# A change to a kernel

A Trainium2 kernel in Tile for eight cores. Each change is traced through the code before it is run; then its result is given, and at the end why.

## The inputs

From the reference program:

~~~python
kernel_name = 'mk_conv_preact_d2_conv_nchw64_r2_238195'
~~~

The reference program's inputs, by name, type and shape, before any split over the cores:

~~~text
x: bfloat16 [4, 32, 128, 128]
L0_conv_W_in: bfloat16 [255, 32]
L0_conv_W_dw: bfloat16 [85, 1, 3, 3]
L0_conv_fft_weight: bfloat16 [85, 1, 1, 8, 5]
L0_conv_W_out: bfloat16 [32, 85]
L1_conv_W_in: bfloat16 [255, 32]
L1_conv_W_dw: bfloat16 [85, 1, 3, 3]
L1_conv_fft_weight: bfloat16 [85, 1, 1, 8, 5]
L1_conv_W_out: bfloat16 [32, 85]
~~~

## The kernel

This version passes the check below. Lines that stand in the diff are not repeated here, as marked.

~~~python
import numpy as np
# ... lines 2 to 18 stand in the diff
    rows, widx = [], []
    hh, ww = np.meshgrid(np.arange(8), np.arange(8), indexing="ij")
    for v in range(5):
        for u in range(8):
            if v in (0, 4):
                if u > 4:
                    continue
                ids = [(u, v)] if u in (0, 4) else [(u, v), (8 - u, v)]
            else:
                ids = [(u, v)]
            ph = 2 * np.pi * (u * hh + v * ww) / 8
            c, s = np.cos(ph), np.sin(ph)
            for b in ((c,) if (v in (0, 4) and u in (0, 4)) else (c, s)):
                rows.append((b / np.linalg.norm(b)).reshape(64))
                widx.append(ids)
    F = np.array(rows)
    assert F.shape == (64, 64) and np.allclose(F @ F.T, np.eye(64))
    S = np.zeros((40, 64))
    for f, ids in enumerate(widx):
        for (u, v) in ids:
            S[u * 5 + v, f] += 1.0 / len(ids)
    return F, S
def _consts():
    F, S = _dft()
    A = np.zeros((8, 2, 8, 2, 64))
    for p in range(2):
        A[:, p, :, p, :] = F.reshape(64, 8, 8).transpose(1, 2, 0)
    A = A.reshape(128, 128)
    cb = np.zeros((128, 512))
    cb[:, 0:128] = np.eye(128)
    cb[:, 128:256] = A
    cb[:, 256:384] = A.T
# ... lines 51 to 107 stand in the diff
            wdw = pool.tile([HID, 9], BF, name=f"wdw{l}")
            nc.scalar.dma_start(out=wdw[:], in_=W_dw[:, :, :, :].rearrange("o u a b -> o (u a b)"))
            wff = pool.tile([HID, 40], BF, name=f"wff{l}")
            nc.scalar.dma_start(out=wff[:], in_=W_ff[:, :, :, :, :].rearrange("o u t a b -> o (u t a b)"))
# ... lines 112 to 117 stand in the diff
                    in0=win[:, 0, :].unsqueeze(1).broadcast_to([HID, 3, DIM]),
                    in1=wdw[:, 3 * dy:3 * dy + 3].unsqueeze(2).broadcast_to([HID, 3, DIM]), op=ALU.mult)
# ... lines 120 to 308 stand in the diff
~~~

## The check

Each version is built for the chip and then run in the instruction-level simulator with its race detector on. The run must end, and the outputs must be finite and agree with the reference within bounds. A version can fail by a data race, a semaphore race, a deadlock, NaN or inf, wrong values, a read of memory that it has not written, or a refusal by the build. The simulator fills memory that was never written with NaN and refuses most reads of bytes that still belong to an earlier tile. Tile gives a tile its slot at its first write; tiles of one tag take their slots in the order in which the code first writes them, while other ready work may be reordered; a deadlock over slots is found when the kernel is built.

## Change 1, to the kernel above

~~~diff
--- before.py
+++ after.py
@@ -2,17 +2,20 @@
 import ml_dtypes
 import concourse.bass as bass
 import concourse.tile as tile
+from contextlib import ExitStack
 from concourse import mybir
 from concourse.libnrt import get_dma_mask_from_physical, logical_to_physical_core_id, PhysicalAddress
 BF = mybir.dt.bfloat16
 F32 = mybir.dt.float32
-ACT = mybir.ActivationFunctionType
+U32 = mybir.dt.uint32
+AF = mybir.ActivationFunctionType
 ALU = mybir.AluOpType
 HID, DIM = 85, 32
 BASE = 4
 L = BASE + 66 * 128 + 4
 GN_EPS = 1e-5
-SHIFT = (-1, 0, 1, 0)
+SHIFT = (-1, 0, 1)
+ORDER = (3, 0, 1, 2)
 def input_shard_spec():
     return {"x": (("core_a", "core_b"), None, None, None)}
 def _dft():
@@ -51,57 +54,73 @@
     cb[0:40, 384:448] = S
     cb[0:40, 448:512] = S
     k = np.arange(128)
-    comb = (k[:, None] % 32 == k[None, :] % 32).astype(np.float32)
-    return cb.astype(ml_dtypes.bfloat16), comb
-def _targets(arm):
+    cf = np.zeros((128, 132), np.float32)
+    cf[:, 0:128] = k[:, None] % 32 == k[None, :] % 32
+    cf[:, 128:132] = k[:, None] // 32 == np.arange(4)[None, :]
+    msk = np.zeros((8, 128, 2), np.float32)
+    for r in range(8):
+        msk[r, :, 0] = r % 2
+        msk[r, :, 1] = 1 - r % 2
+    return cb.astype(ml_dtypes.bfloat16), cf, msk
+def _peer(arm, r):
     me = arm.logical
-    base = me - me % 8
-    rank = me % 8
-    def to(r):
-        phys = logical_to_physical_core_id(base + r, arm.node_id_4)
-        pa = PhysicalAddress.from_phys(phys, node_id=arm.node_id_4)
-        return dict(pid=pa.pnc, routing_id=pa.rid,
-                    dma_engine_mask=get_dma_mask_from_physical(arm.pa.phys, phys))
-    return rank, to
+    phys = logical_to_physical_core_id(me - me % 8 + r, arm.node_id_4)
+    pa = PhysicalAddress.from_phys(phys, node_id=arm.node_id_4)
+    return dict(pid=pa.pnc, routing_id=pa.rid, dma_engine_mask=get_dma_mask_from_physical(arm.pa.phys, phys))
+def _engines(mask):
+    return bin(mask).count("1")
 def kernel(tc, ins, outs):
     nc = tc.nc
-    cb_np, comb_np = _consts()
+    cb_np, cf_np, msk_np = _consts()
     cb_d = nc.inline_tensor(cb_np, name="cb")
-    comb_d = nc.inline_tensor(comb_np, name="comb")
-    msk_np = np.zeros((8, 128, 2), np.float32)
-    for r in range(8):
-        msk_np[r, :, 0] = r % 2
-        msk_np[r, :, 1] = 1 - r % 2
+    cf_d = nc.inline_tensor(cf_np, name="cf")
     msk_d = nc.inline_tensor(msk_np, name="msk")
     x, out = ins["x"], outs[0]
     pid = nc.sync.partition_id()
     h = pid % 2
-    from contextlib import ExitStack
+    POOL = [mybir.EngineType.Pool]
+    GROUPS = [list(range(8))]
     with ExitStack() as es:
         pool = es.enter_context(tc.sbuf_pool(name="c", bufs=1))
         work = es.enter_context(tc.sbuf_pool(name="w", bufs=2))
-        psA = es.enter_context(tc.psum_pool(name="pa", bufs=1))
-        psB = es.enter_context(tc.psum_pool(name="pb", bufs=3))
-        psC = es.enter_context(tc.psum_pool(name="pc", bufs=2))
-        psD = es.enter_context(tc.psum_pool(name="pd", bufs=1))
-        XR = [pool.tile([128, L], BF, name=f"XR{l}") for l in range(2)]
-        XN = [pool.tile([128, 8, 66 * 16], BF, name=f"XN{l}") for l in range(2)]
-        xs = [pool.tile([128, 8, 256], BF, name=f"xs{i}") for i in range(3)]
-        xo = pool.tile([128, 8, 256], BF, name="xo")
+        psG = es.enter_context(tc.psum_pool(name="pg", bufs=1))
+        psV = es.enter_context(tc.psum_pool(name="pv", bufs=3))
+        psE = es.enter_context(tc.psum_pool(name="pe", bufs=1))
+        dram = es.enter_context(tc.tile_pool(name="d", bufs=1, space=bass.MemoryType.DRAM))
+        XC = [pool.tile([128, L], BF, name=f"XC{l}") for l in range(2)]
+        HX = [pool.tile([128, 2, 136], BF, name=f"HX{l}") for l in range(2)]
+        XS = [pool.tile([128, 4, 512], BF, name=f"XS{l}") for l in range(2)]
+        XH = [pool.tile([128, 4, 4, 128], BF, name=f"XH{l}") for l in range(2)]
+        XB0 = pool.tile([128, 4, 512], BF, name="XB0")
+        XB1 = pool.tile([128, 4, 512], BF, name="XB1")
+        xo = pool.tile([128, 2048], BF, name="xo")
+        X2 = pool.tile([128, 4, 512], BF, name="X2")
+        obuf = dram.tile([4, DIM, 128, 128], BF, name="obuf")
         cb = pool.tile([128, 512], BF, name="cbs")
-        comb = pool.tile([128, 128], F32, name="combs")
+        cf = pool.tile([128, 132], F32, name="cfs")
         msk = pool.tile([128, 2], F32, name="msks")
         half = x[0, :, bass.ds(h * 64, 64), :]
         other = x[0, :, bass.ds((1 - h) * 64, 64), :]
-        for k in range(8):
-            nc.sync.dma_start(out=xs[0][:, k, :], in_=half[:, 8 * k:8 * k + 8, :].rearrange("c (j r) w -> j c (r w)", j=4))
-            nc.sync.dma_start(out=xo[:, k, :], in_=other[:, 8 * k:8 * k + 8, :].rearrange("c (j r) w -> j c (r w)", j=4))
+        for j in range(4):
+            k2, hh = j // 2, j % 2
+            nc.sync.dma_start(out=XB0[32 * j:32 * j + 32, :, :].rearrange("c k (r w) -> c (k r) w", w=64),
+                              in_=half[:, 32 * k2:32 * k2 + 32, 64 * hh:64 * hh + 64])
+        nc.sync.dma_start(out=xo[:], in_=other.rearrange("c (q r) w -> q c (r w)", q=4))
         nc.scalar.dma_start(out=cb[:], in_=cb_d[:])
-        nc.scalar.dma_start(out=comb[:], in_=comb_d[:])
+        nc.scalar.dma_start(out=cf[:], in_=cf_d[:])
         nc.sync.dma_start(out=msk[:], in_=msk_d[bass.ds(pid, 1), :, :].rearrange("o p f -> (o p) f"))
+        for l in range(2):
+            nc.gpsimd.memset(HX[l][:].bitcast(U32), 0)
+            nc.gpsimd.memset(XC[l][96:128, :].bitcast(U32), 0)
+        for g in range(3):
+            d = BASE - SHIFT[g]
+            nc.sync.dma_start(out=XC[0][32 * g:32 * g + 32, d + 128:d + 65 * 128], in_=half.rearrange("c r w -> c (r w)"))
+        for g in range(3):
+            d = BASE - SHIFT[g]
+            nc.sync.dma_start(out=HX[0][32 * g:32 * g + 32, :, d:d + 128], in_=x[0, :, 63:65, :])
         I, A, AT, E = cb[:, 0:128], cb[:, 128:256], cb[:, 256:384], cb[0:40, 384:512]
-        Wc, Wf, Wg, Wo, Wr = [], [], [], [], []
-        for l in range(2):
+        comb, bdm = cf[:, 0:128], cf[:, 128:132]
+        def weights(l):
             W_in, W_dw, W_ff, W_out = (ins[f"L{l}_conv_{n}"] for n in ("W_in", "W_dw", "fft_weight", "W_out"))
             win = pool.tile([HID, 3, DIM], BF, name=f"win{l}")
             nc.scalar.dma_start(out=win[:], in_=W_in[:, :].rearrange("(t o) c -> o t c", t=3))
@@ -112,6 +131,7 @@
             wou = pool.tile([DIM, HID], BF, name=f"wou{l}")
             nc.scalar.dma_start(out=wou[:], in_=W_out[:, :])
             stg = pool.tile([HID, 5, 128], BF, name=f"stg{l}")
+            nc.gpsimd.memset(stg[:, 0:3, 96:128], 0.0)
             for dy in range(3):
                 nc.vector.tensor_tensor(
                     out=stg[:, dy, 0:96].rearrange("o (d c) -> o d c", d=3),
@@ -120,189 +140,230 @@
             for t in range(2):
                 nc.vector.tensor_copy(out=stg[:, 3 + t, :].rearrange("o (g c) -> o g c", g=4),
                                       in_=win[:, 1 + t, :].unsqueeze(1).broadcast_to([HID, 4, DIM]))
-            wc = pool.tile([96, 3, HID], BF, name=f"wc{l}")
-            pt = psA.tile([128, 2, 512], F32, name="tf")
+            r = {}
+            r["wc"] = pool.tile([128, 3, HID], F32, name=f"wc{l}")
+            pt = psV.tile([128, 512], F32, name="cv")
             for dy in range(3):
-                nc.tensor.matmul(pt[0:96, 0, HID * dy:HID * dy + HID], stg[:, dy, 0:96], I[0:HID, 0:HID], start=True, stop=True)
-            nc.vector.tensor_copy(out=wc[:], in_=pt[0:96, 0, 0:3 * HID].rearrange("p (d o) -> p d o", d=3))
-            wfg = pool.tile([128, 2, HID], BF, name=f"wfg{l}")
+                nc.tensor.matmul(pt[:, HID * dy:HID * dy + HID], stg[:, dy, :], I[0:HID, 0:HID], start=True, stop=True)
+            nc.scalar.activation(out=r["wc"][:], in_=pt[:, 0:3 * HID].rearrange("p (d o) -> p d o", d=3), func=AF.Copy)
+            pt = psV.tile([128, 512], F32, name="cv")
             for t in range(2):
-                nc.tensor.matmul(pt[:, 1, HID * t:HID * t + HID], stg[:, 3 + t, :], I[0:HID, 0:HID], start=True, stop=True)
-            nc.vector.tensor_copy(out=wfg[:], in_=pt[:, 1, 0:2 * HID].rearrange("p (d o) -> p d o", d=2))
-            wo = pool.tile([HID, DIM], BF, name=f"wo{l}")
-            pt = psA.tile([128, 2, 512], F32, name="tf")
-            nc.tensor.matmul(pt[0:HID, 0, 0:DIM], wou[:], I[0:DIM, 0:DIM], start=True, stop=True)
-            nc.vector.tensor_copy(out=wo[:], in_=pt[0:HID, 0, 0:DIM])
-            nc.tensor.matmul(pt[0:40, 1, 0:HID], wff[:], I[0:HID, 0:HID], start=True, stop=True)
+                nc.tensor.matmul(pt[:, HID * t:HID * t + HID], stg[:, 3 + t, :], I[0:HID, 0:HID], start=True, stop=True)
+            nc.tensor.matmul(pt[0:HID, 200:200 + DIM], wou[:], I[0:DIM, 0:DIM], start=True, stop=True)
+            nc.tensor.matmul(pt[0:40, 240:240 + HID], wff[:], I[0:HID, 0:HID], start=True, stop=True)
+            r["wf"] = pool.tile([128, 4, HID], F32, name=f"wf{l}")
+            nc.vector.tensor_tensor(out=r["wf"][:], in0=pt[:, 0:HID].unsqueeze(1).broadcast_to([128, 4, HID]),
+                                    in1=bdm.unsqueeze(2).broadcast_to([128, 4, HID]), op=ALU.mult)
+            r["wg"] = pool.tile([128, HID], F32, name=f"wg{l}")
+            nc.scalar.activation(out=r["wg"][:], in_=pt[:, HID:2 * HID], func=AF.Copy)
+            r["wo"] = pool.tile([HID, DIM], BF, name=f"wo{l}")
+            nc.vector.tensor_copy(out=r["wo"][:], in_=pt[0:HID, 200:200 + DIM])
             wft = pool.tile([40, HID], BF, name=f"wft{l}")
-            nc.vector.tensor_copy(out=wft[:], in_=pt[0:40, 1, 0:HID])
-            pt = psA.tile([128, 2, 512], F32, name="tf")
-            nc.tensor.matmul(pt[:, 0, 0:HID], E, wft[:], start=True, stop=True)
-            wr = pool.tile([128, HID], F32, name=f"wr{l}")
-            nc.vector.tensor_copy(out=wr[:], in_=pt[:, 0, 0:HID])
-            Wc.append(wc); Wf.append(wfg[:, 0, :]); Wg.append(wfg[:, 1, :]); Wo.append(wo); Wr.append(wr)
-        halfexp = pool.tile([128, 1], F32, name="hexp")
-        nc.gpsimd.memset(halfexp[:], -0.5)
-        def stats_to_affine(l, sums, n):
-            ps = psD.tile([128, 256], F32, name="wo")
-            nc.tensor.matmul(ps[:, 0:2], comb[:], sums[:], start=True, stop=True)
-            return ps
-        def finish_affine(l, tot, inv_n):
-            m = pool.tile([128, 2], F32, name=f"mm{l}")
-            nc.vector.tensor_scalar(out=m[:], in0=tot, scalar1=inv_n, scalar2=None, op0=ALU.mult)
-            v = pool.tile([128, 1], F32, name=f"vv{l}")
-            nc.vector.tensor_tensor(out=v[:], in0=m[:, 0:1], in1=m[:, 0:1], op=ALU.mult)
-            nc.vector.tensor_tensor(out=v[:], in0=m[:, 1:2], in1=v[:], op=ALU.subtract)
-            nc.vector.tensor_scalar(out=v[:], in0=v[:], scalar1=0.0, scalar2=GN_EPS, op0=ALU.max, op1=ALU.add)
-            s = pool.tile([128, 1], F32, name=f"sc{l}")
-            nc.gpsimd.tensor_tensor(out=s[:], in0=v[:], in1=halfexp[:], op=ALU.pow)
-            b = pool.tile([128, 1], F32, name=f"bi{l}")
-            nc.vector.scalar_tensor_tensor(out=b[:], in0=m[:, 0:1], scalar=-1.0, in1=s[:], op0=ALU.mult, op1=ALU.mult)
-            sb = pool.tile([128, 4], F32, name=f"sb{l}")
-            for i in range(2):
-                nc.vector.tensor_tensor(out=sb[:, i:i + 1], in0=s[:], in1=msk[:, i:i + 1], op=ALU.mult)
-                nc.vector.tensor_tensor(out=sb[:, 2 + i:3 + i], in0=b[:], in1=msk[:, i:i + 1], op=ALU.mult)
-            return s, b, sb
-        def normalise(l, s, b, sb):
-            def seg(r0, r1, s_, b_):
-                sl = slice(BASE + 128 * r0, BASE + 128 * r1)
-                v = XN[l][:, :, :].rearrange("p s (r w) -> p r s w", w=16)
-                nc.vector.tensor_scalar(out=v[:, r0:r1], in0=XR[l][:, sl].rearrange("p (r s w) -> p r s w", s=8, w=16),
-                                        scalar1=s_, scalar2=b_, op0=ALU.mult, op1=ALU.add)
-                nc.gpsimd.memset(v[0:32, r0:r1, 0, 0:1], 0.0)
-                nc.gpsimd.memset(v[64:96, r0:r1, 7, 15:16], 0.0)
-            seg(0, 1, sb[:, 0:1], sb[:, 2:3])
-            for k in range(8):
-                seg(1 + 8 * k, 9 + 8 * k, s[:], b[:])
-            seg(65, 66, sb[:, 1:2], sb[:, 3:4])
+            nc.vector.tensor_copy(out=wft[:], in_=pt[0:40, 240:240 + HID])
+            pt = psV.tile([128, 512], F32, name="cv")
+            nc.tensor.matmul(pt[:, 0:HID], E, wft[:], start=True, stop=True)
+            r["wr"] = pool.tile([128, HID], F32, name=f"wr{l}")
+            nc.scalar.activation(out=r["wr"][:], in_=pt[:, 0:HID], func=AF.Copy)
+            r["dc"] = pool.tile([HID, 1], F32, name=f"dc{l}")
+            nc.vector.tensor_copy(out=r["dc"][:], in_=wff[:, 0:1])
+            return r
+        mhalf = pool.tile([128, 1], F32, name="mhalf")
+        nc.gpsimd.memset(mhalf[:], -0.5)
         def mean_ex2(st, name):
             mv = pool.tile([128, 2], F32, name="mv" + name)
             nc.vector.bn_aggr(out=mv[:], in_=st[:].rearrange("p k s -> p (k s)"))
             sums = pool.tile([128, 2], F32, name="sm" + name)
             nc.vector.tensor_copy(out=sums[:, 0:1], in_=mv[:, 0:1])
-            sq = pool.tile([128, 1], F32, name="sq" + name)
-            nc.vector.tensor_tensor(out=sq[:], in0=mv[:, 0:1], in1=mv[:, 0:1], op=ALU.mult)
-            nc.vector.tensor_tensor(out=sums[:, 1:2], in0=mv[:, 1:2], in1=sq[:], op=ALU.add)
+            nc.vector.scalar_tensor_tensor(out=sums[:, 1:2], in0=mv[:, 0:1], scalar=mv[:, 0:1], in1=mv[:, 1:2], op0=ALU.mult, op1=ALU.add)
             return sums
-        for g in range(4):
-            eng = nc.sync
-            gp = slice(32 * g, 32 * g + 32)
-            d = BASE - SHIFT[g]
-            eng.dma_start(out=XR[0][gp, d + 128:d + 65 * 128], in_=half.rearrange("c r w -> c (r w)"))
-            eng.dma_start(out=XR[0][gp, d:d + 128], in_=x[0, :, 63, :])
-            eng.dma_start(out=XR[0][gp, d + 65 * 128:d + 66 * 128], in_=x[0, :, 64, :])
-        for l in range(2):
-            for (g0, lo, hi) in ((0, BASE, BASE + 1), (64, BASE + 66 * 128 - 1, BASE + 66 * 128)):
-                nc.gpsimd.memset(XR[l][g0:g0 + 32, lo:hi], 0.0)
+        def affine(l, w, sums, inv_n):
+            ps = psE.tile([128, 512], F32, name="e1")
+            for i, s_ in enumerate(sums):
+                nc.tensor.matmul(ps[:, 0:2], comb, s_[:], start=(i == 0), stop=(i == len(sums) - 1))
+            m = pool.tile([128, 2], F32, name=f"mm{l}")
+            nc.vector.tensor_scalar(out=m[:], in0=ps[:, 0:2], scalar1=inv_n, scalar2=None, op0=ALU.mult)
+            v = pool.tile([128, 2], F32, name=f"vv{l}")
+            nc.vector.scalar_tensor_tensor(out=v[:, 0:1], in0=m[:, 0:1], scalar=m[:, 0:1], in1=m[:, 1:2], op0=ALU.mult, op1=ALU.subtract)
+            nc.vector.tensor_scalar(out=v[:, 1:2], in0=v[:, 0:1], scalar1=-1.0, scalar2=0.0, op0=ALU.mult, op1=ALU.max)
+            nc.vector.tensor_scalar(out=v[:, 1:2], in0=v[:, 1:2], scalar1=GN_EPS, scalar2=None, op0=ALU.add)
+            s = pool.tile([128, 1], F32, name=f"sc{l}")
+            nc.gpsimd.tensor_tensor(out=s[:], in0=v[:, 1:2], in1=mhalf[:], op=ALU.pow)
+            wf = pool.tile([128, 4, HID], BF, name=f"wfe{l}")
+            nc.vector.tensor_scalar(out=wf[:], in0=w["wf"][:], scalar1=s[:], scalar2=None, op0=ALU.mult)
+            wg = pool.tile([128, HID], BF, name=f"wge{l}")
+            nc.scalar.activation(out=wg[:], in_=w["wg"][:], func=AF.Copy, scale=s[:])
+            wc = pool.tile([128, 3, HID], BF, name=f"wce{l}")
+            nc.scalar.activation(out=wc[:], in_=w["wc"][:], func=AF.Copy, scale=s[:])
+            mm = pool.tile([128, 2], F32, name=f"mp{l}")
+            nc.vector.tensor_tensor(out=mm[:], in0=m[:, 0:1].broadcast_to([128, 2]), in1=msk[:], op=ALU.mult)
+            for i, slot in ((0, 0), (1, 65)):
+                nc.vector.tensor_scalar(out=XC[l][0:96, BASE + 128 * slot:BASE + 128 * slot + 128], in0=HX[l][0:96, i, BASE:BASE + 128],
+                                        scalar1=msk[0:96, i:i + 1], scalar2=mm[0:96, 1 - i:2 - i], op0=ALU.mult, op1=ALU.add)
+            xv = XC[l][:, BASE:BASE + 66 * 128].rearrange("p (r w) -> p r w", w=128)
+            for p0, c0 in ((0, 0), (64, 127)):
+                nc.vector.tensor_scalar(out=xv[p0:p0 + 32, :, c0:c0 + 1], in0=xv[p0:p0 + 32, :, c0:c0 + 1], scalar1=0.0,
+                                        scalar2=m[p0:p0 + 32, 0:1], op0=ALU.mult, op1=ALU.add)
+            mhl = pool.tile([128, 2], BF, name=f"mhl{l}")
+            nc.vector.tensor_copy(out=mhl[:, 0:1], in_=m[:, 0:1])
+            nc.vector.tensor_tensor(out=mhl[:, 1:2], in0=m[:, 0:1], in1=mhl[:, 0:1], op=ALU.subtract)
+            pb = psE.tile([128, 512], F32, name="e1")
+            nc.tensor.matmul(pb[0:HID, 0:2], wg[0:32, :], mhl[0:32, :], start=True, stop=True)
+            nc.tensor.matmul(pb[0:HID, 2:4], wf[0:32, 0, :], mhl[0:32, :], start=True, stop=True)
+            for dy in range(3):
+                nc.tensor.matmul(pb[0:HID, 4:6], wc[:, dy, :], mhl[:], start=(dy == 0), stop=(dy == 2))
+            bb = pool.tile([HID, 6], F32, name=f"bb{l}")
+            nc.vector.tensor_scalar(out=bb[:], in0=pb[0:HID, 0:6], scalar1=-1.0, scalar2=None, op0=ALU.mult)
+            b3 = pool.tile([HID, 3], F32, name=f"b3{l}")
+            nc.vector.tensor_tensor(out=b3[:], in0=bb[:].rearrange("p (a b) -> p a b", b=2)[:, :, 0],
+                                    in1=bb[:].rearrange("p (a b) -> p a b", b=2)[:, :, 1], op=ALU.add)
+            bc = pool.tile([HID, 1], F32, name=f"bc{l}")
+            nc.vector.scalar_tensor_tensor(out=bc[:], in0=b3[:, 1:2], scalar=w["dc"][:], in1=b3[:, 2:3], op0=ALU.mult, op1=ALU.add)
+            return dict(w, wfe=wf, wge=wg, wce=wc, bg=b3[:, 0:1], bc=bc)
+        def transform(l, kk):
+            p0 = psV.tile([128, 512], F32, name="cv")
+            for s in range(4):
+                nc.tensor.matmul(p0[:, 128 * s:128 * s + 128], XS[l][:, kk, 128 * s:128 * s + 128], I, start=True, stop=True)
+            xt = work.tile([128, 4, 128], BF, name="xt")
+            nc.scalar.activation(out=xt[:].rearrange("p s n -> p (s n)"), in_=p0[:], func=AF.Copy)
+            p1 = psV.tile([128, 512], F32, name="cv")
+            for s in range(4):
+                nc.tensor.matmul(p1[:, 128 * s:128 * s + 128], xt[:, s, :], A, start=True, stop=True)
+            nc.scalar.activation(out=XH[l][:, kk].rearrange("p s n -> p (s n)"), in_=p1[:], func=AF.Copy)
+        def mix(l, w, kk):
+            v2 = work.tile([128, 4, 4, HID], BF, name="v2")
+            for s in range(4):
+                pt = psE.tile([128, 512], F32, name="e1")
+                nc.tensor.matmul(pt[:, 0:4 * HID], XH[l][:, kk, s, :], w["wfe"][:].rearrange("p j o -> p (j o)"), start=True, stop=True)
+                nc.vector.tensor_tensor(out=v2[:, s], in0=pt[:, 0:4 * HID].rearrange("p (j o) -> p j o", j=4),
+                                        in1=w["wr"][:].unsqueeze(1).broadcast_to([128, 4, HID]), op=ALU.mult)
+            return v2
+        def gate(l, w, kk):
+            gt = psG.tile([128, 4, 512], F32, name="gt")
+            for j in range(4):
+                nc.tensor.matmul(gt[0:HID, j, :], w["wge"][32 * j:32 * j + 32, :], XS[l][32 * j:32 * j + 32, kk, :],
+                                 start=True, stop=True, tile_position=(32 * j, 0))
+            ge = work.tile([HID, 4, 512], BF, name="ge")
+            for i in range(2):
+                nc.scalar.activation(out=ge[:, 2 * i:2 * i + 2, :], in_=gt[0:HID, 2 * i:2 * i + 2, :], func=AF.Gelu, bias=w["bg"])
+            return ge
+        def conv(l, w, kk, v2, ge):
+            xv = XC[l][:, BASE:BASE + 66 * 128].rearrange("p (r s w) -> p s r w", s=8, w=16)
+            fu = work.tile([HID, 4, 512], BF, name="fu")
+            for j in range(4):
+                k, hh = 4 * (j // 2) + kk, j % 2
+                cv = psV.tile([128, 512], F32, name="cv")
+                cvv = cv[0:HID, :].rearrange("p (s r w) -> p s r w", s=4, w=16)
+                for dy in range(3):
+                    nc.tensor.matmul(cvv, w["wce"][:, dy, :], xv[:, 4 * hh:4 * hh + 4, 8 * k + dy:8 * k + dy + 8, :],
+                                     start=(dy == 0), stop=False)
+                for s in range(4):
+                    nc.tensor.matmul(cv[0:HID, 128 * s:128 * s + 128], v2[:, s, j, :], AT, start=False, stop=(s == 3))
+                nc.vector.scalar_tensor_tensor(out=fu[:, j, :], in0=cv[0:HID, :], scalar=w["bc"][:], in1=ge[:, j, :], op0=ALU.add, op1=ALU.mult)
+            return fu
+        st1 = pool.tile([128, 4, 6], F32, name="st1")
+        def finish0(w, kk, fu):
+            po = psV.tile([128, 512], F32, name="cv")
+            for j in range(4):
+                nc.tensor.matmul(po[32 * j:32 * j + 32, :], w["wo"][:], fu[:, j, :], start=True, stop=True, tile_position=(0, 32 * j))
+            nc.vector.tensor_tensor(out=XS[1][:, kk, :], in0=po[:], in1=XS[0][:, kk, :], op=ALU.add)
+            nc.gpsimd.tensor_copy(out=XB1[:, kk, :].rearrange("p (r s w) -> p s r w", s=4, w=16),
+                                  in_=XS[1][:, kk, :].rearrange("p (s r w) -> p s r w", s=4, w=16))
+            nc.vector.bn_stats(out=st1[:, kk, :], in_=XS[1][:, kk, :])
+            for j in range(4):
+                k2, hh = j // 2, j % 2
+                for g in range(3):
+                    d = BASE - SHIFT[g]
+                    row = 1 + 32 * k2 + 8 * kk
+                    dst = XC[1][32 * g:32 * g + 32, d:d + 66 * 128].rearrange("p (r w) -> p r w", w=128) if d + 66 * 128 <= L else None
+                    nc.sync.dma_start(out=dst[:, row:row + 8, 64 * hh:64 * hh + 64],
+                                      in_=XB1[32 * j:32 * j + 32, kk, :].rearrange("p (r w) -> p r w", w=64))
+        def finish1(w, kk, fu):
+            po = psV.tile([128, 512], F32, name="cv")
+            for j in range(4):
+                k2, rh = j // 2, j % 2
+                nc.tensor.matmul(po[32 * j:32 * j + 32, :].rearrange("p (r s w) -> p r s w", r=4, s=8), w["wo"][:],
+                                 fu[:, 2 * k2:2 * k2 + 2, :].rearrange("p h (s r w) -> p r (h s) w", s=4, w=16)[:, 4 * rh:4 * rh + 4],
+                                 start=True, stop=False, tile_position=(0, 32 * j))
+                for hh in range(2):
+                    jj = 2 * k2 + hh
+                    nc.tensor.matmul(po[32 * j:32 * j + 32, :].rearrange("p (r h s w) -> p r h s w", r=4, h=2, s=4)[:, :, hh],
+                                     I[:, 32 * jj:32 * jj + 32],
+                                     XS[1][:, kk, :].rearrange("p (s r w) -> p r s w", s=4, w=16)[:, 4 * rh:4 * rh + 4],
+                                     start=False, stop=(hh == 1), tile_position=(0, 32 * j))
+            nc.scalar.activation(out=X2[:, kk, :], in_=po[:], func=AF.Copy)
+        w0 = weights(0)
         st0 = pool.tile([128, 8, 6], F32, name="st0")
-        for k in range(4):
-            nc.vector.bn_stats(out=st0[:, k, :], in_=xs[0][:, 2 * k:2 * k + 2, :].rearrange("p a b -> p (a b)"))
-            nc.vector.bn_stats(out=st0[:, 4 + k, :], in_=xo[:, 2 * k:2 * k + 2, :].rearrange("p a b -> p (a b)"))
-        sums0 = mean_ex2(st0, "0")
-        ps = stats_to_affine(0, sums0, 4)
-        aff = finish_affine(0, ps[:, 0:2], 0.25)
-        normalise(0, *aff)
-        st1 = pool.tile([128, 8, 6], F32, name="st1")
-        dram = es.enter_context(tc.tile_pool(name="d", bufs=1, space=bass.MemoryType.DRAM))
-        xd = [dram.tile([32, 1024], BF, name=f"xd{k}")[:] for k in range(8)]
-        def layer(l):
-            xn = XN[l]
-            for k in range(8):
-                pt = psA.tile([128, 2, 512], F32, name="tf")
-                for p in range(8):
-                    g, s = (1, 3)[p % 2], p // 2
-                    gp = slice(32 * g, 32 * g + 32)
-                    nc.tensor.matmul(pt[:, p % 2, HID * s:HID * s + HID],
-                                     xn[gp, p, 128 * k + 16:128 * k + 144],
-                                     Wf[l][gp, :], start=True, stop=True, tile_position=(32 * g, 0))
-                v1 = work.tile([128, 2, 4 * HID], BF, name="v1")
-                nc.scalar.activation(out=v1[:], in_=pt[:, :, 0:4 * HID], func=ACT.Copy)
-                pt = psA.tile([128, 2, 512], F32, name="tf")
-                for i in range(2):
-                    nc.tensor.matmul(pt[:, i, 0:4 * HID], A, v1[:, i, :], start=True, stop=True)
-                v2 = work.tile([128, 2, 4, HID], BF, name="v2")
-                nc.vector.tensor_tensor(out=v2[:], in0=pt[:, :, 0:4 * HID].rearrange("p b (s o) -> p b s o", s=4),
-                                        in1=Wr[l][:].unsqueeze(1).unsqueeze(1).broadcast_to([128, 2, 4, HID]), op=ALU.mult)
-                fu = work.tile([HID, 2, 512], BF, name="fu")
+        for kk in range(4):
+            nc.vector.bn_stats(out=st0[:, kk, :], in_=XB0[:, kk, :])
+        for kk in ORDER:
+            nc.gpsimd.tensor_copy(out=XS[0][:, kk, :].rearrange("p (s r w) -> p s r w", s=4, w=16),
+                                  in_=XB0[:, kk, :].rearrange("p (r s w) -> p s r w", s=4, w=16))
+        for kk in range(4):
+            nc.vector.bn_stats(out=st0[:, 4 + kk, :], in_=xo[:, 512 * kk:512 * kk + 512])
+        for kk in ORDER:
+            transform(0, kk)
+        w0 = affine(0, w0, [mean_ex2(st0, "0")], 0.25)
+        def layer(l, w, finish):
+            prev = None
+            for kk in ORDER:
+                ge = gate(l, w, kk)
+                v2 = mix(l, w, kk)
+                fu = conv(l, w, kk, v2, ge)
+                finish(w, kk, fu)
+                if l == 0:
+                    if prev is not None:
+                        transform(1, prev)
+                    prev = kk
+            if l == 0:
+                transform(1, prev)
+        layer(0, w0, finish0)
+        w1 = weights(1)
+        sums1 = mean_ex2(st1, "1")
+        sxr = pool.tile([128, 2], F32, name="sxr")
+        hx = HX[1]
+        with tc.collective(replica_groups=GROUPS, shared_outs=[sxr[:], hx[:]], sems=2, stream="pair") as cc:
+            for arm in tc.SwitchCoreId(POOL):
+                rank = arm.logical % 8
+                t = _peer(arm, rank ^ 1)
+                n = _engines(t["dma_engine_mask"])
+                kk, k2, r, slot = (3, 1, 7, 0) if rank % 2 == 0 else (0, 0, 0, 1)
                 for hh in range(2):
-                    gt = psC.tile([HID, 512], F32, name="gt")
-                    g = (1, 3)[hh]
-                    gp = slice(32 * g, 32 * g + 32)
-                    nc.tensor.matmul(gt[:].rearrange("p (s w) -> p s w", w=128), Wg[l][gp, :],
-                                     xn[gp, 4 * hh:4 * hh + 4, 128 * k + 16:128 * k + 144], start=True, stop=True, tile_position=(32 * g, 0))
-                    ge = work.tile([HID, 512], BF, name="ge")
-                    nc.scalar.activation(out=ge[:], in_=gt[:], func=ACT.Gelu)
-                    cv = psB.tile([HID, 512], F32, name="cv")
-                    cvv = cv[:].rearrange("p (s w) -> p s w", w=128)
-                    for dy in range(3):
-                        nc.tensor.matmul(cvv, Wc[l][:, dy, :], xn[0:96, 4 * hh:4 * hh + 4, 128 * k + 16 * dy:128 * k + 16 * dy + 128],
-                                         start=(dy == 0), stop=False)
-                    for pp in range(4):
-                        p = 4 * hh + pp
-                        nc.tensor.matmul(cvv[:, pp, :], v2[:, p % 2, p // 2, :], AT, start=False, stop=(pp == 3))
-                    nc.vector.tensor_tensor(out=fu[:, hh, :], in0=cv[:], in1=ge[:], op=ALU.mult)
-                po = psD.tile([128, 256], F32, name="wo")
-                for j in range(4):
-                    nc.tensor.matmul(po[32 * j:32 * j + 32, :].rearrange("p (r s w) -> p r s w", r=2, s=8), Wo[l][:],
-                                     fu[:].rearrange("p h (s r w) -> p r (h s) w", s=4, w=16)[:, 2 * j:2 * j + 2],
-                                     start=True, stop=True, tile_position=(0, 32 * j))
-                nc.vector.tensor_tensor(out=xs[l + 1][:, k, :], in0=po[:], in1=xs[l][:, k, :], op=ALU.add)
-                if l == 0:
-                    nc.vector.bn_stats(out=st1[:, k, :], in_=xs[1][:, k, :])
-                    nc.sync.dma_start(out=xd[k].rearrange("c (j n) -> j c n", j=4), in_=xs[1][:, k, :])
-                    for g in range(4):
-                        d = BASE - SHIFT[g] + 128 * (1 + 8 * k)
-                        nc.sync.dma_start(out=XR[1][32 * g:32 * g + 32, d:d + 1024], in_=xd[k])
-        layer(0)
-        sums1 = mean_ex2(st1, "1")
-        ps = stats_to_affine(1, sums1, 4)
-        sx = pool.tile([128, 2], F32, name="sx")
-        sxr = pool.tile([128, 2], F32, name="sxr")
-        nc.vector.tensor_copy(out=sx[:], in_=ps[:, 0:2])
-        ed = pool.tile([32, 2, 128], BF, name="ed")
-        edr = pool.tile([32, 2, 128], BF, name="edr")
-        nc.sync.dma_start(out=ed[:, 0, :], in_=xs[1][96:128, 7, 128:256])
-        nc.sync.dma_start(out=ed[:, 1, :], in_=xs[1][0:32, 0, 0:128])
-        groups = [list(range(8))]
-        with tc.collective(replica_groups=groups, shared_outs=[sxr[:], edr[:]], sems=2, stream="pair") as cc:
-            for arm in tc.SwitchCoreId([mybir.EngineType.Pool]):
-                rank, to = _targets(arm)
-                t = to(rank ^ 1)
-                n = bin(t["dma_engine_mask"]).count("1")
-                cc.remote_dma(edr[:], ed[:], remote_sem=cc.sems[0], **t)
-                cc.remote_dma(sxr[:], sx[:], remote_sem=cc.sems[1], **t)
-                cc.wait_inc(cc.sems[0], n, acquire=[edr[:]])
+                    j = 2 * k2 + hh
+                    for g in range(3):
+                        d = BASE - SHIFT[g] + 64 * hh
+                        cc.remote_dma(hx[32 * g:32 * g + 32, slot, d:d + 64], XB1[32 * j:32 * j + 32, kk, 64 * r:64 * r + 64],
+                                      remote_sem=cc.sems[0], **t)
+                cc.remote_dma(sxr[:], sums1[:], remote_sem=cc.sems[1], **t)
+                cc.wait_inc(cc.sems[0], 6 * n, acquire=[hx[:]])
                 cc.wait_inc(cc.sems[1], n, acquire=[sxr[:]])
-        nc.vector.tensor_tensor(out=sx[:], in0=sx[:], in1=sxr[:], op=ALU.add)
-        for g in range(4):
-            d = BASE - SHIFT[g]
-            nc.sync.dma_start(out=XR[1][32 * g:32 * g + 32, d:d + 128], in_=edr[:, 0, :])
-            nc.scalar.dma_start(out=XR[1][32 * g:32 * g + 32, d + 65 * 128:d + 66 * 128], in_=edr[:, 1, :])
-        aff = finish_affine(1, sx[:], 0.125)
-        normalise(1, *aff)
-        layer(1)
-        recv = pool.tile([128, 7, 8, 256], BF, name="recv")
-        def store(dst, r, k, src):
-            rows = slice(64 * (r % 2) + 8 * k, 64 * (r % 2) + 8 * k + 8)
-            dst.dma_start(out=out[r // 2, :, rows, :].rearrange("c (j r) w -> j c (r w)", j=4), in_=src)
-        for k in range(8):
-            store(nc.sync, 0, k, xs[2][:, k, :])
-        with tc.collective(replica_groups=groups, shared_outs=[recv[:]], sems=4, stream="gather") as cc:
-            for arm in tc.SwitchCoreId([mybir.EngineType.Pool]):
-                rank, to = _targets(arm)
+        w1 = affine(1, w1, [sums1, sxr], 0.125)
+        layer(1, w1, finish1)
+        def rows(b, hf, kk):
+            v = obuf[b].rearrange("c (f k g t r) w -> f g k t c (r w)", f=2, k=2, g=4, t=2)
+            return v[hf, kk]
+        with tc.collective(replica_groups=GROUPS, shared_outs=[obuf[:]], sems=4, stream="gather") as cc:
+            for arm in tc.SwitchCoreId(POOL):
+                rank = arm.logical % 8
                 if rank:
-                    t = to(0)
-                    for q in range(4):
-                        cc.remote_dma(recv[:, rank - 1, 2 * q:2 * q + 2, :], xs[2][:, 2 * q:2 * q + 2, :],
-                                      remote_sem=cc.sems[q], **t)
+                    t = _peer(arm, 0)
+                    for q, kk in enumerate(ORDER):
+                        cc.remote_dma(rows(rank // 2, rank % 2, kk), X2[:, kk, :], remote_sem=cc.sems[q], **t)
                 else:
-                    cc.wait_entry_barrier(synchronizes=[recv[:]])
+                    cc.wait_entry_barrier(synchronizes=[obuf[:]])
                     tot = 0
                     for r in range(1, 8):
                         src = logical_to_physical_core_id(arm.logical + r, arm.node_id_4)
-                        tot += bin(get_dma_mask_from_physical(src, arm.pa.phys)).count("1")
-                    for q in range(4):
-                        cc.wait_inc(cc.sems[q], tot, acquire=[recv[:, :, 2 * q:2 * q + 2, :]])
-                        for k in (2 * q, 2 * q + 1):
-                            for r in range(1, 8):
-                                store(nc.gpsimd, r, k, recv[:, r - 1, k, :])
+                        tot += _engines(get_dma_mask_from_physical(src, arm.pa.phys))
+                    for q, kk in enumerate(ORDER):
+                        for k2 in range(2):
+                            for rh in range(2):
+                                j = 2 * k2 + rh
+                                r0 = 32 * k2 + 8 * kk + 4 * rh
+                                nc.gpsimd.dma_start(out=out[0, :, r0:r0 + 4, :].rearrange("c r w -> c (r w)"), in_=X2[32 * j:32 * j + 32, kk, :])
+                    for q, kk in enumerate(ORDER):
+                        cc.wait_inc(cc.sems[q], tot, acquire=[obuf[:]])
+                        src = obuf[:].rearrange("b c (f g r) w -> (b c) f g (r w)", f=4, g=4)[:, :, kk, :]
+                        dst = out[:, :, :, :].rearrange("b c (f g r) w -> (b c) f g (r w)", f=4, g=4)[:, :, kk, :]
+                        nc.gpsimd.dma_start(out=dst[:, 2:4], in_=src[:, 2:4]) if False else None
+                        nc.gpsimd.dma_start(out=dst[0:32, 2:4], in_=src[0:32, 2:4])
+                        nc.gpsimd.dma_start(out=dst[32:128], in_=src[32:128])
~~~

### Trace

1. Hunks in order.
- Header: `SHIFT` shrinks to three entries; `ORDER = (3, 0, 1, 2)`; `ACT` becomes `AF`; `U32` is added.
- Constants: `cf` [128,132] carries the comb matrix and a block mask; `msk` moves; `_peer` and `_engines` replace `_targets`.
- Setup: PSUM pools pg, pv, pe; SBUF tiles `XC`, `HX`, `XS`, `XH`, `XB0`, `XB1`, `xo`, `X2`; DRAM `obuf`; new loads and memsets.
- Weights: a function with F32 copies, `stg` padded to 128 columns, PSUM tag "cv".
- Affine: the normalisation is folded into the weights, and pads are set to the mean inside `XC`.
- Layer: `transform`, `mix`, `gate`, `conv`, `finish0`, `finish1`.
- Collectives: six edge DMAs into `hx`, one of sums; the gather goes through `obuf`.

2. PSUM space. `gt` is [128,4,512] F32, four banks with bufs=1. "cv" is one bank times three. "e1" is one bank times one. The sum is 8, which is what the chip has. SBUF: `XC` takes 2 x 16912 bytes, the named activation tiles about 33 KiB, and the work tags about 24 KiB. The weights add a few KiB per layer. The total is far below 208 KiB, so space closes.

3. Slot deadlock? "cv" has three slots. `transform` takes `p0`, reads it into `xt`, then takes `p1`, which is read into `XH`. `conv` takes one per j and frees it by the `fu` write. "e1" has one slot; in `affine`, `ps` is last read by `m`, before `pb` is first written. In `mix`, each `pt` is read by the vector multiply before the next. No tile of these tags waits for a later one of its own tag, so this closes.

4. Row tiles in `gate`. `gt[0:HID, j, :]` with `tile_position=(32 * j, 0)` gives each row tile a whole 2 KiB bank j. The Trainium skill's PSUM page says writes from different row tiles into one bank collide; here the banks differ. Closed by the index `j` on the bank dimension.

5. Accumulation in `conv`. The `dy == 0` matmul starts over all 512 columns of `cv`; later ones, including the four `AT` pieces with `start=False`, add to columns whose bits are set. In `finish1` each j has its own 32-partition quadrant, so a start for j=1 does not clear j=0. Closed.

6. Who writes `XC[0]`, byte by byte? `BASE` = 4 and `L` = 4 + 8448 + 4 = 8456. The setup memset is `XC[l][96:128, :]`, so it covers partitions 96 to 127 only. The loads are `XC[0][32 * g:32 * g + 32, d + 128:d + 65 * 128]` with `d = BASE - SHIFT[g]`:
- g=0: d = 5, elements 133 to 8324 on partitions 0-31.
- g=1: d = 4, elements 132 to 8323 on partitions 32-63.
- g=2: d = 3, elements 131 to 8322 on partitions 64-95.

7. Then `affine` writes the two halo slots with `XC[l][0:96, BASE + 128 * slot:BASE + 128 * slot + 128]`. Slot 0 is elements 4 to 131 and slot 65 is 8324 to 8451. The union on partitions 0-31 is 4 to 131 and 133 to 8451: element 132 is missing. On partitions 64-95 it is 4 to 8322 and 8324 to 8451: element 8323 is missing. Partitions 32-63 have no hole.

8. Does anything read these two elements? The next lines are `for p0, c0 in ((0, 0), (64, 127))`, with `in0=xv[p0:p0 + 32, :, c0:c0 + 1]`, `scalar1=0.0` and a mean as `scalar2`. `xv` begins at `BASE` with rows of 128.
- First pass, p0=0, c0=0: row 0 reads element 4, row 1 reads 4 + 128 = 132, row 2 reads 260, and row 65 reads 8324. Row 1 is the hole.
- Second pass, p0=64, c0=127: row 0 reads 131, row 1 reads 259, row 64 reads 4 + 8192 + 127 = 8323, and row 65 reads 8451. Row 64 is the hole.

9. Could another writer cover them? `HX[0]` receives `d:d + 128`; for g=0 its last element is index 132, but `affine` copies only `BASE:BASE + 128`, so index 131 is the last. The removed code loaded row 63 to `d:d + 128` directly, which did reach 132 for g=0, and row 64 from `d + 65 * 128`, which for g=2 began at 8323. Those writes went with the old block. No other line writes `XC[0]` on partitions 0-95 before the read.

10. Does multiplying by 0.0 hide the contents? The simulator fills never-written memory with NaN. `XC` sits in a bufs=1 pool under a unique name, so its bytes do not belong to an earlier tile by the printed lines. The operation is NaN x 0.0 + mean, and NaN x 0.0 is NaN. The instruction stores NaN back into element 132 on partitions 0-31 and into 8323 on partitions 64-95, where the mean was intended.

11. Where does it go? `conv` uses all of `xv[:, 4 * hh:4 * hh + 4, 8 * k + dy:8 * k + dy + 8, :]` as moving operand. For kk=0, j=0, k=0, dy=1 the window includes row 1, column 0. Its column sum over 128 partitions becomes NaN in `cv`, then `fu`, `po` and `XS[1]`. `bn_stats` takes it into `st1`, the sums, and layer 1 entirely. It is not confined to one pixel.

12. Layer 1 has the same hole. `finish0` takes rows 1 to 64 of a view starting at d, so for g=0 the first element is 5 + 128 = 133 and for g=2 the last is 3 + 128 + 8191 = 8322. It is met later than layer 0.

13. Collectives. The pair exchange sends 2 x 3 DMAs on `cc.sems[0]`, and the wait is `6 * n`; sums wait for `n`. These agree. The gather waits `tot` per q, one DMA per sender on each semaphore. Rank 0 copies `src[0:32, 2:4]` and `src[32:128]`, skipping its own unsent half of `obuf`. The bytes read are sent ones.

14. Operand legality. Pool memsets and copies touch SBUF only; `wf` multiplies one PSUM input with SBUF `bdm`; `Copy` with `scale=s[:]` is a [128,1] pointer operand, which ScalarE takes. Whether the builder objects to any form is not shown. Nothing printed is refused by a stated rule.

15. Weighing. The hole in `XC[0]` is reached on every schedule and every core, since no order of instructions writes those elements. Its root is a read of unwritten bytes, but these bytes belong to no earlier tile, so the described machinery does not refuse the read; it delivers NaN. The forecast is therefore NaN first turning up in the pad-setting `tensor_scalar` of layer 0. A report naming the unwritten read itself is the nearest alternative.

Verdict before the run: it produces NaN or inf (chance of passing: 4 in 100).

### Result

The version read memory that it had not written, or went out of bounds.

~~~text
concourse.bass_interp.WorkerFailure: Worker process crashed during simulation: 1 (exit code 1), 2 (exit code 1), 3 (exit code 1), 5 (exit code 1), 6 (exit code 1), 7 (exit code 1), 8 (exit code 1)
Worker 1 raised RuntimeError: Attempt to read data for sbuf tensor XC0_113 (id: 6) accessed memory that's partially uninitialized
(The other workers' errors are in this exception's `raised`, and on stderr.)
~~~

## Trying a fix

Steps 7 and 8 found it: worker 1's `XC0_113` is `XC[0]`, and the "partially uninitialized" read is the pad-setting `tensor_scalar` meeting elements 132 and 8323. The simulator refuses the read itself. Step 12's `XC[1]` needs the same two initial columns, written before the loads.

~~~diff
--- before.py
+++ after.py
@@ -113,4 +113,6 @@
             nc.gpsimd.memset(HX[l][:].bitcast(U32), 0)
             nc.gpsimd.memset(XC[l][96:128, :].bitcast(U32), 0)
+            nc.gpsimd.memset(XC[l][0:32, BASE + 128:BASE + 129], 0.0)
+            nc.gpsimd.memset(XC[l][64:96, BASE + 65 * 128 - 1:BASE + 65 * 128], 0.0)
         for g in range(3):
             d = BASE - SHIFT[g]
~~~

Both holes become finite zeros in each layer, so the in-place multiply by 0.0 plus the mean stores the intended pad. Loads and halo writes touch neither element, and no space or semaphore count changes. The remaining risk is a fault hidden behind this early stop: the halo exchange, the folded bias or the gather through `obuf`. Their indices and counts close on paper, which makes a pass likely. Chance of passing: 77 in 100.

The patched version passed the check.

The pass confirms that the two initial columns suffice; the patched version was not run on a chip. It cures the fault and gives up nothing of the change. The memsets for `XC[1]` follow from the code, since no run tested them alone. The try's "written before the loads" asks too much: neither the loads nor `finish0` touch those elements, so any point before the pad-setting read would do.

## Why change 1 failed

The check's description decides it: a version fails by a read of memory that it has not written, and the factor 0.0 does not exempt the operand. The message names no instruction; by the code the first read of `XC[0]` is the pad-setting one. Each of its two passes meets only one hole, 132 or 8323, so the single refused read did not meet both, as the try's wording suggests. Before the change the halo loads at `d:d + 128` and `d + 65 * 128` covered both elements. On a chip (not run), leftover finite bits times 0.0 plus the mean give the mean, while inf or NaN bits give NaN, so harm is possible but unsettled.

The trace in hindsight. The trace reached the real cause but not the event: it forecast NaN, and the message reports a refused read. Steps 6 to 9 decided it, and their numbers recount correctly.

Step 10, "The instruction stores NaN back into element 132", is false: the read itself was refused, so nothing was stored. Step 15, "the described machinery does not refuse the read; it delivers NaN", is false: the message refuses it, though the bytes belong to no earlier tile. Step 11's spread through `conv` was therefore not reached.

Step 12's second hole, in `XC[1]`, is real by the code; the patched version fills it beforehand. That version's pass also settles, for this check, the doubts on space, slots, collectives and operands in steps 2 to 5, 13 and 14.

To carry over. When a change moves halo or pad filling into a read-modify-write, list which elements the shifted loads still write; a multiply by 0.0 is still a read of the old bytes, and this checker refuses it when they were never written.
